# A change to a kernel

A Trainium2 kernel in Tile. Each change is traced through the code before it is run; then its result is given, and at the end why.

## The inputs

From the reference program:

~~~python
kernel_name = 'mk_gps_d4_gnn_r32_a7efb1'
~~~

The reference program's inputs, by name, type and shape:

~~~text
x: float32 [3125, 256]
src: int32 [50000]
dst: int32 [50000]
edge_attr_32: float32 [50000, 32]
edge_type_4: int32 [50000]
edge_weight: float32 [50000]
L0_gnn_self_W: float32 [256, 256]
L0_gnn_self_b: float32 [256]
L0_gnn_rel_W: float32 [4, 256, 256]
L0_mix_W_qk: float32 [2, 256, 256]
L0_mix_b_qk: float32 [2, 256]
L0_mix_W_v: float32 [256, 256]
L0_mix_b_v: float32 [256]
L0_mix_gamma: float32 [256]
L0_mix_beta: float32 [256]
L0_ffn_gate_w: float32 [256, 8]
L0_ffn_gate_b: float32 [8]
L0_ffn_w1: float32 [8, 256, 1024]
L0_ffn_b1: float32 [8, 1024]
L0_ffn_w2: float32 [8, 1024, 256]
L0_ffn_b2: float32 [8, 256]
L1_gnn_lin_W: float32 [256, 256]
L1_gnn_att_src: float32 [4, 64]
L1_gnn_att_dst: float32 [4, 64]
L1_gnn_lin_edge_W: float32 [256, 32]
L1_gnn_att_edge: float32 [4, 64]
L1_gnn_bias: float32 [256]
L1_mix_kln_weight: float32 [8, 1, 32]
L1_mix_kln_bias: float32 [8, 1, 32]
L1_mix_vln_weight: float32 [8, 1, 32]
L1_mix_vln_bias: float32 [8, 1, 32]
L1_ffn_Wr: float32 [256, 8]
L1_ffn_br: float32 [8]
L1_ffn_W1: float32 [8, 256, 512]
L1_ffn_b1: float32 [8, 512]
L1_ffn_W2: float32 [8, 512, 256]
L1_ffn_b2: float32 [8, 256]
L1_ffn_gamma: float32 [256]
L1_ffn_beta: float32 [256]
L2_gnn_W: float32 [256, 256]
L2_gnn_bias: float32 [256]
L2_gnn_gamma: float32 [256]
L2_gnn_beta: float32 [256]
L2_mix_t: float32 [4]
L2_mix_w_qkv: float32 [256, 384]
L2_mix_mem_kv: float32 [2, 4, 32, 4]
L2_mix_w_out: float32 [128, 256]
L2_mix_b_out: float32 [256]
L2_mix_g_out: float32 [256]
L2_mix_g_pre: float32 [256]
L2_ffn_router_w1: float32 [256, 128]
L2_ffn_router_b1: float32 [128]
L2_ffn_router_w2: float32 [128, 6]
L2_ffn_router_b2: float32 [6]
L2_ffn_expert_w1: float32 [6, 256, 256]
L2_ffn_expert_b1: float32 [6, 256]
L2_ffn_expert_w2: float32 [6, 256, 256]
L2_ffn_expert_b2: float32 [6, 256]
L2_ffn_expert_w3: float32 [6, 256, 256]
L2_ffn_expert_b3: float32 [6, 256]
L3_gnn_W_l: float32 [256, 256]
L3_gnn_b_l: float32 [256]
L3_gnn_W_r: float32 [256, 256]
L3_gnn_gamma: float32 [256]
L3_gnn_beta: float32 [256]
L3_mix_ln1_g: float32 [256]
L3_mix_ln1_b: float32 [256]
L3_mix_Wx: float32 [256, 256]
L3_mix_bx: float32 [256]
L3_mix_Wq: float32 [32, 4]
L3_mix_Wk: float32 [32, 4]
L3_mix_Wv: float32 [32, 32]
L3_mix_Wo: float32 [256, 256]
L3_mix_bo: float32 [256]
L3_mix_ln2_g: float32 [256]
L3_mix_ln2_b: float32 [256]
L3_mix_W1: float32 [256, 1024]
L3_mix_b1: float32 [1024]
L3_mix_W2: float32 [1024, 256]
L3_mix_b2: float32 [256]
L3_ffn_W_gat: float32 [256, 16]
L3_ffn_att_src: float32 [4, 4]
L3_ffn_att_dst: float32 [4, 4]
L3_ffn_b_gat: float32 [16]
L3_ffn_ln_gamma: float32 [16]
L3_ffn_ln_beta: float32 [16]
L3_ffn_W1: float32 [4, 256, 512]
L3_ffn_b1: float32 [4, 512]
L3_ffn_W2: float32 [4, 512, 256]
L3_ffn_b2: float32 [4, 256]
L3_ffn_edge_index: int32 [2, 32768]
~~~

## The kernel

This version passes the check below. Parts that the changes do not touch are left out, as marked.

~~~python
import numpy as np
import concourse.bass as bass
import concourse.tile as tile
from concourse import mybir
from concourse.masks import make_identity
F32 = mybir.dt.float32
BF16 = mybir.dt.bfloat16
I32 = mybir.dt.int32
AF = mybir.ActivationFunctionType
OP = mybir.AluOpType
AX = mybir.AxisListType
PSUM = bass.MemoryType.PSUM
ENGINES = [e for e in mybir.EngineType if e != mybir.EngineType.Unassigned]
DRAM = bass.MemoryType.DRAM
P = 128
N = 3125
T = 25
# ... lines 18 to 21 left out
C1 = -(-E1 // P)
E2 = 32768
C2 = E2 // P
# ... lines 25 to 31 left out
CAP = 489
AHEAD = 12
HALO = 40
CB = 16
RING = 35
T2 = 16
BIG = 2.0 ** 100
def rows(t):
# ... lines 40 to 45 stand in the diff
    for g in gens:
        for v in g:
            yield v
def drive(*gens):
    live = list(gens)
    while live:
        for g in list(live):
            for _ in range(g[1]):
# ... lines 54 to 58 left out
def beside(main, *others):
    for i, _ in enumerate(main):
# ... lines 61 to 67 left out
class Net:
    def __init__(self, tc, a, out):
# ... lines 70 to 72 left out
        self.one_hots = 8
        self.pump = None
    def ps(self, n=512, name="mm", parts=P):
        return self.psum.tile([P, 512], F32, name=name)[:parts, :n]
    def mm(self, out, pairs):
        last = len(pairs) - 1
        for i, (l, r) in enumerate(pairs):
            m = self.nc.tensor.matmul(out, l, r, start=(i == 0), stop=(i == last))
            if self.pump is not None:
                self.pump.after(m.ins, out.free_size())
    def evac(self, out, in_):
        self.flip ^= 1
        if self.flip:
            self.nc.scalar.copy(out, in_)
# ... lines 87 to 92 left out
    def rowb(self, pool, name, ap=None):
        ap = self.a[name] if ap is None else ap
        n = int(np.prod(ap.shape))
        return self.load(pool, "rb_" + name, bcast_rows(ap, n), [P, n])
    def row1(self, pool, name, ap=None):
        ap = self.a[name] if ap is None else ap
# ... lines 99 to 113 left out
    def ln_rows(self, pool, src, dst, name, n=T):
        mv, rs = self.stats(pool, src, n, name)
        for t in range(n):
            self.nc.vector.tensor_scalar(dst(t), src(t), mv[:, t, 0:1], rs[:, t:t + 1],
                                         op0=OP.subtract, op1=OP.mult)
    def transpose_group(self, src, dst, t0, n):
        for k in range(2):
# ... lines 121 to 124 left out
            self.evac(dst[:, k, t0 * P:(t0 + n) * P], p)
    def norm_tiles(self, t0, n):
# ... lines 127 to 132 left out
        for t in tl:
            nc.vector.tensor_scalar(self.xn[:, t, :], self.x[:, t, :], mv[:, t, 0:1], rs[:, t:t + 1],
                                    op0=OP.subtract, op1=OP.mult)
# ... lines 136 to 169 left out
        full = list(shape)
# ... lines 171 to 174 left out
        nc.vector.tensor_reduce(mx, s, axis=AX.X, op=OP.max)
        nc.vector.tensor_tensor(oh, s, mx[:, :, None].to_broadcast(full), op=OP.is_lt)
        nc.vector.scalar_tensor_tensor(oh, oh, float(e), iota, op0=OP.mult, op1=OP.add)
        nc.vector.tensor_reduce(ix, oh, axis=AX.X, op=OP.min)
# ... lines 179 to 201 left out
    def softmax_last(self, pool, s, full, name, scale=None):
# ... lines 203 to 205 left out
        nc.vector.tensor_reduce(m, s, axis=AX.X, op=OP.max)
        nc.vector.tensor_sub(s, s, b)
        nc.scalar.activation(s, s, AF.Exp)
        nc.vector.tensor_reduce(m, s, axis=AX.X, op=OP.add)
# ... lines 210 to 215 left out
        full = [P, T, e]
# ... lines 217 to 222 left out
    def block_mask(self, pool, name, parts, cols, pw, cw, c0=0):
# ... lines 224 to 228 left out
        base = pw * (c0 // cw)
# ... lines 230 to 234 left out
    def edges(self, pool, src, dst, nch, name):
# ... lines 236 to 240 left out
        g["dstf"] = pool.tile([P, nch], F32, name=name + "dstf")
        nc.vector.tensor_copy(g["dstf"], g["dst"])
# ... lines 243 to 245 left out
        self.nc.tensor.transpose(p, g["dstf"][:, c:c + 1].to_broadcast([P, P]), self.ident)
        return p
    def edge_rank(self, g, pool, deg=None):
# ... lines 249 to 251 left out
        if deg is not None:
            lo = pool.tile([P, n], I32, name="lo")
            hi = pool.tile([P, n], I32, name="hi")
            lof = pool.tile([P, n], F32, name="lof")
            hif = pool.tile([P, n], F32, name="hif")
            nc.vector.tensor_scalar(lo, g["dst"], 127, None, op0=OP.bitwise_and)
            nc.vector.tensor_scalar(hi, g["dst"], 7, None, op0=OP.logical_shift_right)
            nc.vector.tensor_copy(lof, lo)
            nc.vector.tensor_copy(hif, hi)
            pd = self.ps(T, name="acc")
        for c in range(n):
            p = self.dst_row(g, c)
            junk = pool.tile([P, P], F32, name="junk", bufs=3)
            nc.vector.scalar_tensor_tensor(junk, p, g["dstf"][:, c:c + 1], self.tri, op0=OP.is_equal,
                                           op1=OP.mult, accum_out=rank[:, c:c + 1])
            if deg is not None:
                l = pool.tile([P, P], BF16, name="ohl", bufs=3)
                h = pool.tile([P, T], BF16, name="ohh", bufs=3)
                nc.vector.tensor_scalar(l, self.iota_row, lof[:, c:c + 1], None, op0=OP.is_equal)
                nc.vector.tensor_scalar(h, self.iota_row[:, :T], hif[:, c:c + 1], None, op0=OP.is_equal)
                nc.tensor.matmul(pd, l, h, start=(c == 0), stop=(c == n - 1))
            yield
        if deg is not None:
            nc.vector.tensor_copy(deg, pd)
        nc.vector.tensor_scalar(rank, rank, 0.5, 8192.0, op0=OP.is_gt, op1=OP.mult)
        nc.vector.tensor_add(g["idx"], rank, g["dstf"])
    def gather(self, pool, name, table, idx, w, bufs):
        t = pool.tile([P, w], F32, name=name, bufs=bufs)
        self.nc.gpsimd.indirect_dma_start(out=t, out_offset=None, in_=table,
                                          in_offset=bass.IndirectOffsetOnAxis(ap=idx, axis=0))
        return t
    def scatter(self, table, idx, src, op=None):
        kw = {} if op is None else {"compute_op": op}
        return self.nc.gpsimd.indirect_dma_start(out=table, out_offset=bass.IndirectOffsetOnAxis(ap=idx, axis=0),
# ... lines 286 to 297 left out
    def zero_tables(self, name, n=NT):
        ts = []
        z = self.zeros[:, None, :].to_broadcast([P, T, D])
        for i in range(n):
            t = self.dram.tile([NP, D], F32, name=f"{name}{i}")
            self.nc.sync.dma_start(t.rearrange("(p a) f -> p a f", p=P), z)
            ts.append(t)
        return ts
    def seg_sum(self, pool, g, table, gidx, weight, ts):
        nc = self.nc
        n = g["n"]
        G, S = {}, {}
        for i in range(n + LAG + 1):
# ... lines 311 to 313 left out
            if 0 <= c < n:
                p = self.dst_row(g, c)
                e = pool.tile([P, P], F32, name="E", bufs=3)
                if weight is None:
                    nc.vector.tensor_scalar(e, p, g["dstf"][:, c:c + 1], None, op0=OP.is_equal)
                else:
                    nc.vector.tensor_scalar(e, p, g["dstf"][:, c:c + 1], weight[:, c:c + 1],
                                            op0=OP.is_equal, op1=OP.mult)
                pm = self.ps(D, name="g")
                nc.tensor.matmul(pm, e, G.pop(c), start=True, stop=True)
                S[c] = pool.tile([P, D], F32, name="S", bufs=NT + 2)
                nc.scalar.copy(S[c], pm)
            c -= 1
            if c >= 0:
                self.scatter(ts[c % NT], g["idx"][:, c:c + 1], S.pop(c), OP.add)
            yield
    def one_hot(self, pool, g, c, weight=None):
        ts = near(c, g["tiles"])
        w = len(ts) * P
        e = pool.tile([P, 2 * P], F32, name="E", bufs=self.one_hots)
        if weight is None:
            self.nc.vector.tensor_scalar(e[:, :w], self.iota2[:, :w], g["dl"][:, c:c + 1], None, op0=OP.is_equal)
        else:
            self.nc.vector.tensor_scalar(e[:, :w], self.iota2[:, :w], g["dl"][:, c:c + 1], weight[:, c:c + 1],
                                         op0=OP.is_equal, op1=OP.mult)
        return [(t, e[:, j * P:(j + 1) * P]) for j, t in enumerate(ts)]
    def to_tiles(self, pool, g, c, rows_c, A, w, close, weight=None):
        for t, e in self.one_hot(pool, g, c, weight):
            first = c == 0 or t not in near(c - 1, g["tiles"])
            last = c == g["n"] - 1 or t not in near(c + 1, g["tiles"])
            if first:
                A[t] = self.ps(w, name="seg")
# ... lines 346 to 351 stand in the diff
        w = D + count
        ring = [pool.tile([P, w], F32, name=f"G{i}") for i in range(ahead + 4)]
        if count:
            for r in ring:
                nc.vector.memset(r[:, D:], 1.0)
        A = {}
        for i in range(n + ahead):
            if i < n:
                nc.gpsimd.indirect_dma_start(out=ring[i % len(ring)][:, :D], out_offset=None, in_=table,
# ... lines 361 to 367 stand in the diff
        for i, t in enumerate(ts):
            v = t.rearrange("(t p) f -> p t f", p=P)[:, t0:t0 + n, :]
            if i == 0:
                nc.sync.dma_start(out, v)
            else:
                w = pool.tile([P, 5, D], F32, name="tsum", bufs=4)
                nc.sync.dma_start(w[:, :n], v)
                nc.vector.tensor_add(out, out, w[:, :n])
    def gat_tables(self, name, pool, proj, ss, sd, d):
# ... lines 377 to 394 left out
        ts = []
        for i in range(NTG):
            t = self.dram.tile([NP, w], F32, name=f"{name}acc{i}")
            nc.sync.dma_start(t.rearrange("(t p) f -> p t f", p=P), rest if i else first)
            ts.append(t)
        return src_t, ts
    def gat(self, pool, g, tables, d, eatt=None):
        nc = self.nc
        src_t, ts = tables
        n = g["n"]
        wp, wa = 4 * d + 4, 4 * (d + 1)
        full = [P, 4, d + 1]
        heads = lambda ap: ap.rearrange("p (h f) -> p h f", h=4)
        G, CUR, ATT, E, PEN, PA, MC, PM, S = ({} for _ in range(9))
        def scores(c):
            att = ATT[c] = pool.tile([P, 4], F32, name="att", bufs=4)
            nc.vector.tensor_add(att, G[c][:, 4 * d:], CUR[c][:, wa + 4:])
            if eatt is not None:
# ... lines 413 to 415 left out
            pa = PA[c] = self.ps(name="ga")
            for h in range(4):
                nc.tensor.transpose(pa[:, h * P:(h + 1) * P], att[:, h:h + 1].to_broadcast([P, P]), self.ident)
            e = E[c] = pool.tile([P, P], F32, name="E", bufs=3)
            nc.vector.tensor_scalar(e, pd, g["dstf"][:, c:c + 1], None, op0=OP.is_equal)
            pen = PEN[c] = pool.tile([P, P], F32, name="pen", bufs=3)
            nc.scalar.activation(pen, e, AF.Identity, bias=self.neg, scale=HI)
        def messages(c):
            am = pool.tile([P, 4, P], F32, name="am", bufs=2)
            nc.vector.tensor_tensor(am, heads(PA.pop(c)), PEN.pop(c)[:, None, :].to_broadcast([P, 4, P]), op=OP.add)
            mc = MC[c] = pool.tile([P, 4], F32, name="mc", bufs=4)
            nc.vector.tensor_reduce(mc, am, axis=AX.X, op=OP.max)
            att = ATT.pop(c)
# ... lines 429 to 431 left out
            nc.vector.tensor_mul(msg[:, :, :d], heads(G.pop(c)[:, :4 * d]),
                                 msg[:, :, d:d + 1].to_broadcast([P, 4, d]))
            pm = PM[c] = self.ps(wa, name="gm")
            nc.tensor.matmul(pm, E.pop(c), msg.rearrange("p h f -> p (h f)"), start=True, stop=True)
        def fold(c):
            cur, mc = CUR.pop(c), MC.pop(c)
            new = S[c] = pool.tile([P, wa + 8], F32, name="S", bufs=4)
            ab = pool.tile([P, 2, 4], F32, name="ab", bufs=3)
            nc.scalar.copy(new[:, wa + 4:], cur[:, wa + 4:])
# ... lines 441 to 446 left out
            nc.vector.tensor_mul(v, heads(PM.pop(c)), ab[:, 1, :, None].to_broadcast(full))
# ... lines 448 to 453 left out
        for i in range(n + LAG + 5):
# ... lines 455 to 457 left out
            if 0 <= c < n:
                CUR[c] = self.gather(pool, "cur", ts[c % NTG], g["dst"][:, c:c + 1], wa + 8, 8)
# ... lines 460 to 478 left out
        full = [P, n, 4, d + 1]
# ... lines 480 to 563 left out
    def rows_of(self, pool, pos, n, place):
        nc = self.nc
        ti = pool.tile([P, n], I32, name="so_ti")
        lo = pool.tile([P, n], F32, name="so_lo")
# ... lines 568 to 572 left out
        nc.vector.scalar_tensor_tensor(place, lo, float(n), pos, op0=OP.mult, op1=OP.add)
# ... lines 574 to 582 left out
    def by_source(self, pool, table):
# ... lines 584 to 587 left out
        g["dl"] = pool.tile([P, C1], F32, name="e3dl")
        nc.vector.tensor_copy(g["src"], v[:, :, 0])
        with self.tc.tile_pool(name="bs", bufs=1) as tmp:
            lo = self.first_nodes(tmp, self.sixteenths(tmp, "bs", 13))
            nc.vector.tensor_sub(g["dl"], v[:, :, 1], lo)
# ... lines 593 to 607 left out
    def first_edges(self, idx, deg):
        with self.tc.tile_pool(name="fe", bufs=1) as pool:
# ... lines 610 to 613 left out
    def breaks(self, pool, dlin, n):
# ... lines 615 to 622 left out
        with self.tc.tile_pool(name="br", bufs=1) as tmp:
# ... lines 624 to 643 left out
        ps = [self.ps(4 * per) for _ in range(4)]
# ... lines 645 to 653 left out
    def gat_near(self, pool, g, table, pre, pen, d, close):
# ... lines 655 to 658 left out
        ring = pool.tile([P, RING, 4, f], F32, name="ring")
# ... lines 660 to 662 left out
        def spans(c0, c1):
            while c0 < c1:
                e = min(c1, c0 - c0 % RING + RING)
                yield c0, e, ring[:, c0 % RING:c0 % RING + e - c0]
                c0 = e
        def batch(b):
            c0 = b * CB
            lo, hi = (c0 + 1 if b else 0), min(c0 + CB + 1, n)
            for s, e, r in spans(lo, hi):
                nc.vector.tensor_add(att[:, s + 1:e + 1, :], r[:, :, :, d + 1], pre[:, s:e, :])
            v = att[:, lo + 1:hi + 1, :]
            nc.vector.scalar_tensor_tensor(v, v, 0.2, v, op0=OP.mult, op1=OP.max)
            yield
            p = self.ps(P + 2 * HALO, name="ga", parts=4 * CB)
            for k, (o, w, i) in enumerate(((0, HALO, P - HALO), (HALO, P, 0), (HALO + P, HALO, 0))):
# ... lines 678 to 692 left out
            q = self.ps(8 * CB, name="ga")
# ... lines 694 to 702 left out
        A = {}
        live = []
        for i in range(n + late):
            if i < n:
                nc.gpsimd.indirect_dma_start(out=ring[:, i % RING].rearrange("p h f -> p (h f)"), out_offset=None,
                                             in_=table,
                                             in_offset=bass.IndirectOffsetOnAxis(ap=g["src"][:, i:i + 1], axis=0))
            for b in range(nb):
                if i == min(b * CB + CB, n - 1) + 8:
                    live.append(batch(b))
            for s in list(live):
                if next(s, self) is self:
                    live.remove(s)
            c = i - late
            if c >= 0:
# ... lines 718 to 724 stand in the diff
        f = d + 2
        full = [P, 4, d + 1]
        def close(t, acc):
            pr = pool.tile([P, 4, f], F32, name="self", bufs=2)
            nc.sync.dma_start(pr.rearrange("p h f -> p (h f)"), table[t * P:(t + 1) * P, :])
            s = acc.rearrange("p (h f) -> p h f", h=4)
            m = pool.tile([P, 4], F32, name="c_m", bufs=2)
            ab = pool.tile([P, 2, 4], F32, name="c_ab", bufs=2)
            nc.vector.tensor_scalar(ab[:, 0, :], s[:, :, d + 1], nodeg[:, t:t + 1], None, op0=OP.add)
            nc.vector.tensor_max(m, ab[:, 0, :], aself[:, t, :])
            nc.vector.tensor_sub(ab[:, 0, :], ab[:, 0, :], m)
            nc.vector.tensor_sub(ab[:, 1, :], aself[:, t, :], m)
            nc.scalar.activation(ab, ab, AF.Exp)
            o = pool.tile(full, F32, name="c_o", bufs=2)
            nc.vector.tensor_mul(o, s[:, :, :d + 1], ab[:, 0, :, None].to_broadcast(full))
            v = pr[:, :, :d + 1]
            nc.vector.tensor_mul(v, v, ab[:, 1, :, None].to_broadcast(full))
            nc.vector.tensor_add(o, o, v)
            rd = pool.tile([P, 4, 1], F32, name="c_r", bufs=2)
            nc.vector.tensor_scalar(rd, o[:, :, d:], eps, None, op0=OP.add)
            nc.vector.reciprocal(rd, rd)
            nc.vector.tensor_mul(o[:, :, :d], o[:, :, :d], rd.to_broadcast([P, 4, d]))
            out(t, o[:, :, :d])
        return close
    def linear_table(self, name, pool, w, bias=None):
        t_d = self.dram.tile([NP, D], F32, name=name)
        def fill(t0, n):
            for t in range(t0, t0 + n):
# ... lines 753 to 755 left out
                if bias is None:
# ... lines 757 to 761 left out
    def bn_relu_add(self, pool, h, gamma, beta):
        nc = self.nc
        full = [P, T, D]
        p = self.ps(D, name="acc")
# ... lines 766 to 770 left out
        p = self.ps(D, name="acc")
# ... lines 772 to 782 left out
    def bn_start(self, pool):
# ... lines 784 to 788 left out
        nc.gpsimd.memset(b["n"], float(P))
        nc.gpsimd.affine_select(b["n"], b["n"], pattern=[[0, 1]], base=T - 2, channel_multiplier=-1,
                                compare_op=OP.is_ge, fill=float(TAIL))
# ... lines 792 to 869 left out
    def l0_close(self, pool, closed):
# ... lines 871 to 873 left out
        def close(t, acc):
            deg, rd = self.deg[:, t:t + 1], self.rdeg[:, t:t + 1]
            nc.scalar.copy(deg, acc[:, D:])
            nc.vector.tensor_scalar(rd, deg, 1.0, None, op0=OP.max)
            nc.vector.reciprocal(rd, rd)
            s = pool.tile([P, D], F32, name="cs", bufs=2)
            nc.vector.scalar_tensor_tensor(s, acc[:, :D], rd, b, op0=OP.mult, op1=OP.add)
            p = self.ps(D)
            self.mm(p, [(self.tok(t, k), w[:, k, :]) for k in range(2)])
            nc.vector.tensor_add(s, s, p)
            nc.vector.scalar_tensor_tensor(self.x[:, t, :], s, 0.0, self.x[:, t, :], op0=OP.max, op1=OP.add)
            closed.add(t)
# ... lines 886 to 913 left out
            p = self.ps(D + 1, name="acc")
# ... lines 915 to 957 left out
    def l0_ffn(self, pool, lean=False, pr=None):
        nc, a = self.nc, self.a
        NE, FF = 8, 1024
        full = [P, T, NE]
# ... lines 962 to 975 left out
        before = self.ps(T * NE)
        nc.tensor.matmul(before, self.triu, ohf, start=True, stop=True)
# ... lines 978 to 992 left out
        nc.vector.tensor_reduce(pos, pre, axis=AX.X, op=OP.add)
        kept = pool.tile([P, T], F32, name="kept")
        nc.vector.tensor_scalar(kept, pos, float(CAP), None, op0=OP.is_lt)
        slot = pool.tile([P, T], F32, name="slot")
# ... lines 997 to 1000 left out
        nc.vector.scalar_tensor_tensor(wi, idx, float(CAP), slot, op0=OP.mult, op1=OP.add)
        nc.vector.tensor_scalar(slot, pos, float(CAP - 1), None, op0=OP.min)
        nc.vector.scalar_tensor_tensor(ri, idx, float(CAP), slot, op0=OP.mult, op1=OP.add)
# ... lines 1004 to 1010 left out
        for e in range(NE):
# ... lines 1012 to 1032 left out
            for i, (m0, m) in enumerate(mt):
# ... lines 1034 to 1037 left out
                if lean:
                    jk = pool.tile([P, D], F32, name="jk")
                    nc.vector.scalar_tensor_tensor(jk[:m], y[:m], 0.0, y[:m], op0=OP.mult, op1=OP.mult,
                                                   accum_out=inf[:m, 4 * e + i:4 * e + i + 1])
# ... lines 1042 to 1049 left out
        nc.vector.tensor_reduce(fin, inf, axis=AX.X, op=OP.add)
# ... lines 1051 to 1088 left out
        we = self.load(pool, "line", wtile(a["L1_gnn_lin_edge_W"]))
# ... lines 1090 to 1129 left out
        we = self.load(pool, "line", wtile(a["L1_gnn_lin_edge_W"]))
# ... lines 1131 to 1200 left out
        kv = [self.ps(P, name="acc"), self.ps(P, name="acc")]
# ... lines 1202 to 1256 left out
        full = [P, T * 8, 32]
# ... lines 1258 to 1276 left out
        kv = [self.ps(P, name="acc"), self.ps(P, name="acc")]
# ... lines 1278 to 1297 left out
    def l1_ffn(self, pool, after=None):
        nc, a = self.nc, self.a
        NE, FF = 8, 512
        full = [P, 1, NE]
# ... lines 1302 to 1307 left out
        nc.vector.tensor_reduce(mean, part, axis=AX.X, op=OP.add)
# ... lines 1309 to 1315 left out
        nc.vector.tensor_scalar(sc, rw, float(N), float(CAP), op0=OP.mult, op1=OP.max)
        nc.vector.reciprocal(sc, sc)
        nc.vector.tensor_scalar(sc, sc, float(CAP), None, op0=OP.mult)
# ... lines 1319 to 1391 left out
    def l2_mix(self, pool):
# ... lines 1393 to 1406 left out
        for t in range(T):
            junk = pool.tile([P, D], F32, name="junk")
# ... lines 1409 to 1421 left out
        nc.vector.tensor_reduce(mcol, mk, axis=AX.X, op=OP.max)
# ... lines 1423 to 1432 left out
        pc = self.ps(P, name="acc")
        psm = self.ps(1, name="acc")
# ... lines 1435 to 1450 left out
        for t0 in range(0, T, 4):
# ... lines 1452 to 1459 left out
            for i in range(n):
# ... lines 1461 to 1463 left out
                junk = pool.tile([P, D], F32, name="junk")
# ... lines 1465 to 1479 left out
    def l2_ffn(self, pool, after=None):
# ... lines 1481 to 1536 left out
    def l3_gnn_end(self, pool, ts):
# ... lines 1538 to 1544 left out
        for t0 in range(0, T, 5):
            self.table_sum(pool, ts, t0, 5, h[:, t0:t0 + 5, :])
            for t in range(t0, t0 + 5):
# ... lines 1548 to 1551 left out
                junk = pool.tile([P, D], F32, name="junk", bufs=2)
# ... lines 1553 to 1558 left out
    def l3_close(self, pool, own, bn):
        nc = self.nc
        def close(t, acc):
            h = pool.tile([P, D], F32, name="c_h", bufs=3)
            s = pool.tile([P, 1], F32, name="c_s", bufs=2)
            nc.sync.dma_start(h, own[t * P:(t + 1) * P, :])
            nc.vector.scalar_tensor_tensor(h, acc, self.rdeg[:, t:t + 1], h, op0=OP.mult, op1=OP.add)
            j = pool.tile([P, D], F32, name="c_j")
            nc.scalar.activation(j, h, AF.Square, accum_out=s)
            nc.scalar.activation(s, s, AF.Sqrt)
            nc.vector.tensor_scalar(s, s, 1e-12, None, op0=OP.max)
            nc.vector.reciprocal(s, s)
            nc.vector.tensor_scalar(h, h, s, None, op0=OP.mult)
            self.bn_tile(bn, t, h)
        return close
    def l3_mix(self, pool, hT=None):
# ... lines 1575 to 1598 left out
        with self.tc.tile_pool(name="att3", bufs=1) as pool_a:
# ... lines 1600 to 1635 left out
            pk = self.ps(D, name="acc", parts=32)
            psm = self.ps(1, name="acc", parts=32)
# ... lines 1638 to 1676 left out
        with self.tc.tile_pool(name="mlp3", bufs=1) as pool_m:
# ... lines 1678 to 1696 left out
        full = [P, T, 16]
# ... lines 1698 to 1715 left out
        full = [P, T, 16]
# ... lines 1717 to 1759 left out
    def route_lists(self, pool):
        nc, a = self.nc, self.a
        rec = pool.tile([P, C2, 2], F32, name="rec4")
        place = pool.tile([P, C2], I32, name="place4")
        with self.tc.tile_pool(name="rl", bufs=1) as tmp:
# ... lines 1765 to 1767 left out
    def route_places(self, pool, place):
        nc = self.nc
        G = 4
        n, per = C2, 32
        dst = self.load(pool, "r_dst", self.a["dst2"], dtype=I32)
        ka = self.bits(pool, dst, "r_a", None, 127)
        kt = self.bits(pool, dst, "r_t", 7)
        by = pool.tile([P, 2, T2, n], BF16, name="r_by")
        hi, lo = by[:, 0], by[:, 1]
# ... lines 1777 to 1786 left out
        def tiles(c0, w):
            oh = pool.tile([P, per, T2], BF16, name="r_oht", bufs=2)[:, :w]
            nc.vector.tensor_tensor(oh, self.iota2[:, None, :T2].to_broadcast([P, w, T2]),
                                    kt[:, c0:c0 + w, None].to_broadcast([P, w, T2]), op=OP.is_equal)
            return oh
        def within(g):
            oh = pool.tile([P, G, P], BF16, name="r_oha", bufs=2)
            nc.vector.tensor_tensor(oh, ioa, ka[:, g * G:(g + 1) * G, None].to_broadcast([P, G, P]), op=OP.is_equal)
            return oh
        for c0 in range(0, n, per):
            oht = tiles(c0, per)
            p = self.ps(per * T2, name="acc")
            for g in range(c0 // G, (c0 + per) // G):
                oha = within(g)
                for j in range(G):
                    k = g * G + j - c0
                    nc.tensor.matmul(p[:, k * T2:(k + 1) * T2], oha[:, j, :], oht[:, k, :], start=True, stop=True)
                yield
            nc.scalar.copy(lo[:, :, c0:c0 + per], p.rearrange("p (c t) -> p t c", t=T2))
        nc.vector.memset(self.deg2, 0.0)
        nc.vector.tensor_reduce(self.deg2[:, :T2], lo, axis=AX.X, op=OP.add)
        base = self.starts(pool, self.deg2[:, :T2], T2)
        one = pool.tile([P, n], BF16, name="r_one")
        nc.vector.memset(one, 1.0)
        for t in range(T2):
# ... lines 1812 to 1815 left out
            nc.vector.tensor_tensor_scan(w[:, 1:], one[:, 1:], lo[:, t, :n - 1], 0.0, OP.mult, OP.add)
            nc.vector.tensor_scalar(wi, w, base[:, t:t + 1], None, op0=OP.add)
            nc.vector.tensor_scalar(wl, wi, 255, None, op0=OP.bitwise_and)
            nc.vector.tensor_copy(lo[:, t, :], wl)
            nc.vector.tensor_sub(hi[:, t, :], wi, wl)
            yield
        per //= 2
        for c0 in range(0, n, per):
            oht = tiles(c0, per)
            q = self.ps(per * 2 * T2, name="acc")
            for g in range(c0 // G, (c0 + per) // G):
# ... lines 1827 to 1830 left out
                nc.vector.tensor_scalar(at, b, self.iop, None, op0=OP.is_equal)
                for j in range(G):
                    c = g * G + j
                    nc.vector.scalar_tensor_tensor(m[:, j, :], b[:, j, :], ka[:, c:c + 1], self.triu16,
                                                   op0=OP.is_equal, op1=OP.mult)
                yield
                for j in range(G):
                    c = g * G + j
                    k = c - c0
                    v = q[:, k * 2 * T2:(k + 1) * 2 * T2]
                    nc.tensor.matmul(v, at[:, j, :], by[:, :, :, c], start=True, stop=False)
                    nc.tensor.matmul(v[:, T2:], m[:, j, :], oht[:, k, :], start=False, stop=True)
            sel = pool.tile([P, per, 2 * T2], F32, name="r_sel", bufs=2)
            nc.vector.tensor_tensor(sel.rearrange("p c (b t) -> p c b t", b=2),
                                    q.rearrange("p (c b t) -> p c b t", b=2, t=T2),
                                    oht[:, :, None, :].to_broadcast([P, per, 2, T2]), op=OP.mult)
            nc.vector.tensor_reduce(pos[:, c0:c0 + per], sel, axis=AX.X, op=OP.add)
        self.rows_of(pool, pos, n, place)
        nc.vector.tensor_scalar(kt, kt, T2 - 0.5, 65536.0, op0=OP.is_gt, op1=OP.mult)
        nc.vector.tensor_add(place, place, kt)
        nc.vector.tensor_reduce(self.beyond, kt, axis=AX.X, op=OP.add)
    def route_check(self, pool, table, ok):
        nc = self.nc
        rec = self.load_all(pool, "rec6", table, 2)
        bad = pool.tile([P, 5], F32, name="rc_b")
        nc.vector.memset(bad, 0.0)
        nc.vector.tensor_copy(bad[:, 4:5], self.beyond)
        dst = pool.tile([P, C2], F32, name="rc_d")
# ... lines 1859 to 1871 stand in the diff
        rec = self.load_all(pool, "rec7", table, 2)
        g = {"n": C2, "tiles": T2}
# ... lines 1874 to 1880 stand in the diff
        p = self.ps(T * 16)
        for t in range(T):
            self.mm(p[:, t * 16:(t + 1) * 16], [(self.tok(t, k), w[:, k, :]) for k in range(2)])
        nc.vector.tensor_copy(h, p.rearrange("p (t f) -> p t f", f=16))
        s = []
        for n in ("src", "dst"):
            at = self.rowb(pool, "L3_ffn_att_" + n)
# ... lines 1888 to 1890 left out
            nc.vector.tensor_reduce(r.rearrange("p t h -> p (t h)"),
                                    m.rearrange("p t (h e) -> p (t h) e", e=4), axis=AX.X, op=OP.add)
# ... lines 1893 to 1895 left out
        for t0, t1 in ((0, T2), (T2, T)):
# ... lines 1897 to 1908 left out
        for t in range(T2):
            self.scatter_apart(seed.name, seed, sidx[:, t:t + 1], s[1][:, t, :])
        aself = keep.tile([P, T, 4], F32, name="aself")
        nc.vector.tensor_add(aself, s[0], s[1])
        nc.vector.scalar_tensor_tensor(aself, aself, 0.2, aself, op0=OP.mult, op1=OP.max)
        gin = keep.tile([P, T, 16], F32, name="gin")
        nc.vector.tensor_copy(gin[:, T2:], h[:, T2:])
        pre = keep.tile([P, C2, 4], F32, name="pre")
        self.spread(pool, pre, seed, penc)
        return g, rows_d, aself, gin, pre
    def l3_gates(self, pool, gin, par, r, t0, n):
        nc = self.nc
        full = [P, n, 16]
# ... lines 1922 to 1926 left out
        nc.vector.tensor_reduce(m, o, axis=AX.X, op=OP.add)
# ... lines 1928 to 1930 left out
        nc.vector.tensor_reduce(s, sq, axis=AX.X, op=OP.add)
# ... lines 1932 to 1936 left out
        nc.vector.tensor_reduce(sc, o.rearrange("p t (h e) -> p t e h", e=4), axis=AX.X, op=OP.add)
# ... lines 1938 to 1940 left out
        for k in range(2):
            mx, o1, i1 = tl([], f"g_mx{k}"), tl([4], f"g_oh{k}"), tl([], f"g_ix{k}")
            nc.vector.tensor_reduce(mx, sc, axis=AX.X, op=OP.max)
            nc.vector.tensor_tensor(o1, sc, mx[:, :, None].to_broadcast(fe), op=OP.is_lt)
            nc.vector.scalar_tensor_tensor(o1, o1, 4.0, par["iota"][:, :n], op0=OP.mult, op1=OP.add)
            nc.vector.tensor_reduce(i1, o1, axis=AX.X, op=OP.min)
            nc.vector.tensor_tensor(o1, par["iota"][:, :n], i1[:, :, None].to_broadcast(fe), op=OP.is_equal)
# ... lines 1948 to 1996 left out
    def tail_regular(self, sorted_r):
        nc, tc, a = self.nc, self.tc, self.a
        tp = lambda name: tc.tile_pool(name=name, bufs=1)
        with tp("g3") as gp, tp("ffn3") as fp, Banks(self, mm=4, ga=2, seg=2):
            nodeg = gp.tile([P, T], F32, name="nodeg")
            nc.vector.tensor_scalar(nodeg, self.deg2, 0.5, -BIG, op0=OP.is_lt, op1=OP.mult)
# ... lines 2003 to 2005 left out
            pen, penc = self.breaks(gp, self.dlin2, C2)
# ... lines 2007 to 2021 left out
            close = self.gat_close(gp, rows_d, 4, aself, nodeg, 1e-16, out)
            drive((self.gat_near(gp, g, rows_d, pre, pen, 4, close), 4), (experts, 3))
    def tail_general(self):
        nc, tc, a = self.nc, self.tc, self.a
        tp = lambda name: tc.tile_pool(name=name, bufs=1)
        plain = dict(mm=6, acc=2)
        att = dict(mm=2, g=2, ga=2, gm=2)
        with Banks(self, **att), tp("g3") as gp:
            g2 = self.edges(gp, a["src2"], a["dst2"], C2, "e2")
            g2["idx"] = gp.tile([P, C2], I32, name="e2idx")
# ... lines 2032 to 2036 left out
        with Banks(self, **plain), tp("ffn3") as p:
            self.l3_ffn_end(p, tabs[1])
    def destinations(self, pool):
        self.g["dst"] = self.load(pool, "e1dst", self.a["dst"], dtype=I32)
        self.g["dstf"] = pool.tile([P, C1], F32, name="e1dstf")
        self.nc.vector.tensor_copy(self.g["dstf"], self.g["dst"])
    def bits(self, pool, nodes, name, shift, mask=None):
        n = nodes.shape[1]
        i = pool.tile([P, n], I32, name=name + "_i")
        f = pool.tile([P, n], F32, name=name)
        if mask is None:
            self.nc.vector.tensor_scalar(i, nodes, shift, None, op0=OP.logical_shift_right)
        else:
            self.nc.vector.tensor_scalar(i, nodes, mask, None, op0=OP.bitwise_and)
        self.nc.vector.tensor_copy(f, i)
        return f
    def sixteenths(self, pool, name, base, n=C1):
        i = pool.tile([P, n], I32, name=name + "_i")
        f = pool.tile([P, n], F32, name=name)
        self.nc.gpsimd.iota(i, pattern=[[1, n]], base=base, channel_multiplier=0)
        self.nc.vector.tensor_scalar(i, i, 4, None, op0=OP.logical_shift_right)
        self.nc.vector.tensor_copy(f, i)
        return f
    def first_nodes(self, pool, lim):
        v = pool.tile([P, lim.shape[1]], F32, name="lo128")
# ... lines 2062 to 2067 stand in the diff
        dc = pool.tile([per, 4, P], F32, name="od_dc")
        edge = pool.tile([1, lin_size(n) - n * P], F32, name="od_e")
        nc.vector.memset(edge[:, :HALO], -1.0)
        nc.vector.memset(edge[:, HALO:], 8000.0)
        nc.sync.dma_start(dlin[:, :HALO], edge[:, :HALO])
        nc.sync.dma_start(dlin[:, HALO + n * P:], edge[:, HALO:])
        p = self.ps(4 * P, parts=per)
        for q in range(4):
            m = min(per, n - per * q)
            nc.tensor.transpose(p[:m, q * P:(q + 1) * P], dstf[:, q * per:q * per + m], self.ident)
# ... lines 2078 to 2083 left out
        nc.vector.scalar_tensor_tensor(jk, mine, 0.0, dh[:, :, HALO - 1:P + HALO - 1], op0=OP.add, op1=OP.is_lt,
                                       accum_out=bad[:per, 0:1])
        nc.vector.tensor_tensor(jk, mine, dh[:, :, :P], op=OP.is_equal)
        nc.vector.scalar_tensor_tensor(jk, mine, float(N), jk, op0=OP.is_lt, op1=OP.mult, accum_out=bad[:per, 1:2])
    def uneven(self, pool, base, nk, bad):
# ... lines 2089 to 2091 left out
        nc.vector.tensor_add(even, even, base)
        nc.vector.tensor_mul(even, even, even)
        nc.vector.tensor_scalar(even, even, 384.0 * 384.0, None, op0=OP.is_gt)
        nc.vector.tensor_reduce(bad, even, axis=AX.X, op=OP.add)
    def none_bad(self, pool, bad, ok):
        nc = self.nc
        p = self.ps(bad.shape[1])
        nc.tensor.matmul(p, self.ones, bad, start=True, stop=True)
        tot = pool.tile([P, 1], F32, name="nb_s")
        nc.vector.tensor_reduce(tot, p, axis=AX.X, op=OP.add)
        nc.vector.tensor_scalar(ok, tot, 0.5, None, op0=OP.is_lt)
    def value(self, ok):
        return self.nc.values_load(ok[0:1, 0:1], engines=ENGINES, min_val=0, max_val=1,
                                   skip_runtime_bounds_check_because="a comparison gives 0 or 1")
    def regular(self, pool, g):
# ... lines 2107 to 2119 stand in the diff
        self.counts(pool, self.bits(pool, g["src"], "rg_k", 7), C1, T, self.sbase)
# ... lines 2121 to 2128 stand in the diff
        g = self.g
        with tc.tile_pool(name="keepf", bufs=1) as keep, tc.tile_pool(name="dramf", bufs=1, space=DRAM) as dram:
            self.dram = dram
# ... lines 2132 to 2138 stand in the diff
            pr0, gate0 = self.l0_gate(keep)
            order = tp("order")
            op = order.__enter__()
            place = op.tile([P, C1], I32, name="place")
            rec = op.tile([P, C1, 3], F32, name="rec")
            with tp("gl0") as gp, Banks(self, **sums):
                gi = gp.tile([P, C1], I32, name="gi")
                closed = set()
                with tp("set0") as sp:
                    ty = self.load(sp, "type", a["type"], dtype=I32)
                    nc.vector.scalar_tensor_tensor(gi, g["src"], 4.0, ty, op0=OP.mult, op1=OP.add)
                    nc.scalar.copy(rec[:, :, 2], self.load(sp, "weight", a["weight"]))
                    dst = self.load(sp, "dst", a["dst"], dtype=I32)
                    nc.scalar.copy(rec[:, :, 0], dst)
                    nc.scalar.copy(rec[:, :, 1], g["src"])
                    skey = self.bits(sp, g["src"], "skey", 7)
                    for _ in self.sort_places(sp, skey, C1, T, self.sbase, place, 200):
                        pass
                with tp("mix0") as mp:
                    drive((self.seg_near(gp, g, self.h_tab, gi, self.l0_close(gp, closed), True), 3),
                          (self.l0_mix(mp), 1), (self.norm_after(closed, self.mixed, then=gate0), 1))
            with Banks(self, **plain):
                sorted_e = dram.tile([P * C1, 3], F32, name="by_src")
                send = self.send(sorted_e, place, rec, C1)
# ... lines 2163 to 2168 left out
            with tp("att1") as gp:
                closed, self.mixed = set(), set()
                pre = gp.tile([P, 4 * EG, 4], F32, name="pre")
                nodeg = gp.tile([P, T], F32, name="nodeg")
                nc.vector.tensor_scalar(nodeg, self.deg, 0.5, -BIG, op0=OP.is_lt, op1=OP.mult)
                pen, penc = self.breaks(gp, self.dlin, C1)
                self.one_hots = 4
                with Banks(self, **plain), tp("set1") as p:
                    table, aself, vb = self.l1_near_setup(gp, p, pre, penc)
                def add_x(t, o):
# ... lines 2179 to 2185 stand in the diff
            with Banks(self, **plain):
                route = tp("route")
                rec4, place4 = self.route_lists(route.__enter__())
                by_dst = dram.tile([P * C2, 2], F32, name="by_dst")
                nc.sync.dma_start(by_dst.rearrange("(p c) f -> p (c f)", p=P).rearrange("p (k f) -> p k f", k=2),
                                  self.zeros[:, None, :].to_broadcast([P, 2, D]))
                self.dlin2 = dram.tile([1, lin_size(C2)], F32, name="dlin2")
                send4 = self.send(by_dst, place4, rec4, C2)
# ... lines 2194 to 2206 left out
            self.one_hots = 8
            norms = dict(mm=3, acc=2, seg=2, bn=1)
            with Banks(self, **norms), tp("bn2") as bp:
                with tp("gl2") as gp:
# ... lines 2211 to 2213 left out
                    def close2(t, acc):
                        h = gp.tile([P, D], F32, name="c_h", bufs=3)
                        nc.vector.tensor_add(h, acc, b)
                        self.bn_tile(bn, t, h)
                    with tp("mix2") as mp:
                        drive((self.seg_near(gp, gr, tab, gr["src"], close2, weight=wgt), 3), (self.l2_mix(mp), 1))
# ... lines 2220 to 2222 left out
            with Banks(self, **plain):
                with tp("set3") as sp, tp("ffn2") as p:
                    tab, fill3 = self.linear_table("tab3", sp, self.load(sp, "wl", wtile(a["L3_gnn_W_lT"])))
                    own, fill_own = self.linear_table("self3", sp, self.load(sp, "wr", wtile(a["L3_gnn_W_rT"])),
# ... lines 2227 to 2241 left out
            with Banks(self, **norms), tp("bn3") as bp:
                with tp("gl3") as gp:
                    bn = self.bn_start(gp)
                    with tp("mix3") as mp:
                        drive((self.seg_near(gp, g, tab, g["src"], self.l3_close(gp, own, bn)), 2),
                              (self.l3_mix(mp, self.xnT), 1))
# ... lines 2248 to 2254 left out
    def general(self):
        nc, tc, a = self.nc, self.tc, self.a
        g = self.g
        with tc.tile_pool(name="keepg", bufs=1) as keep, tc.tile_pool(name="dramg", bufs=1, space=DRAM) as dram:
            self.dram = dram
            wgt = self.load(keep, "wgt", a["weight"])
            self.destinations(keep)
            g["idx"] = keep.tile([P, C1], I32, name="e1idx")
            self.eatt = keep.tile([P, C1, 4], F32, name="eatt")
            tp = lambda name: tc.tile_pool(name=name, bufs=1)
            plain = dict(mm=6, acc=2)
            edges = dict(mm=3, acc=2, g=3)
            att = dict(mm=2, g=2, ga=2, gm=2)
            acc0 = self.zero_tables("acc0_")
            with Banks(self, **edges):
                with tp("gl0") as gp:
                    gi = gp.tile([P, C1], I32, name="gi")
# ... lines 2272 to 2328 left out
    def build(self):
        nc, tc, a = self.nc, self.tc, self.a
        with tc.tile_pool(name="keep", bufs=1) as keep, tc.tile_pool(name="dramk", bufs=1, space=DRAM) as dramk:
# ... lines 2332 to 2340 left out
            self.ln = (keep.tile([P, T, 6], F32, name="ln_st"), keep.tile([P, T, 2], F32, name="ln_mv"),
                       keep.tile([P, T], F32, name="ln_rs"))
# ... lines 2343 to 2345 left out
            with Banks(self, mm=6), tc.tile_pool(name="reg", bufs=1) as p:
# ... lines 2347 to 2359 left out
    def constants(self, pool):
# ... lines 2361 to 2387 left out
        self.iota2 = pool.tile([P, 2 * P], F32, name="iota_row")
        with self.tc.tile_pool(name="cst", bufs=1) as tmp:
# ... lines 2390 to 2392 left out
        self.iota_row = self.iota2[:, :P]
# ... lines 2394 to 2404 left out
class Banks:
    def __init__(self, net, **bufs):
        self.net, self.bufs = net, bufs
        assert sum(bufs.values()) <= 8
    def __enter__(self):
        self.ctx = self.net.tc.tile_pool(name="psum", bufs=1, space=PSUM)
        self.pool = self.ctx.__enter__()
        self.net.psum = self
        return self
    def __exit__(self, *e):
        self.net.psum = None
        return self.ctx.__exit__(*e)
    def tile(self, shape, dtype, name):
        return self.pool.tile(shape, dtype, name=name, bufs=self.bufs[name])
# ... lines 2419 to 2477 left out
~~~

## The check

Each version is built for the chip and then run in the instruction-level simulator with its race detector on. The run must end, and the outputs must be finite and agree with the reference within bounds. A version can fail by a data race, a semaphore race, a deadlock, NaN or inf, wrong values, a read of memory that it has not written, or a refusal by the build. The simulator fills memory that was never written with NaN and refuses most reads of bytes that still belong to an earlier tile. Tile gives a tile its slot at its first write; tiles of one tag take their slots in the order in which the code first writes them, while other ready work may be reordered; a deadlock over slots is found when the kernel is built. The race detector takes semaphore waits and drains, with what follows from them, as order. Queue order serves between TensorE's matmuls and transposes, except in the row-tile case below; on another engine it does not order a compute instruction's write after an earlier compute instruction's read, whatever the distance. It also counts as data races, when nothing orders them, two engines on one PSUM bank and 32-partition quadrant, reads included; two matmuls from different row tiles of one tiling mode into one bank and quadrant; and two Pool instructions in which different Q7 cores both read or both write the same 16 partitions, the cores being counted from each operand's start partition. A wait on an engine's compute instruction covers its earlier compute instructions. Most reads of SBUF or PSUM bytes last written under another tensor's name are refused, padding included.

## Change 1, to the kernel above

~~~diff
--- before.py
+++ after.py
@@ -40,6 +40,9 @@
     return TAIL if t == T - 1 else P
 def near(c, nt=T):
     return range(max(0, (c - 3) >> 4), min(nt - 1, (c + 3) >> 4) + 1)
+def window(c, nt=T):
+    ts = near(c, nt)
+    return ts[0] + ts[-1]
 def lin_size(n):
     return HALO + -(-n // CB) * CB * P + HALO
 def chain(*gens):
@@ -346,6 +349,36 @@
             self.nc.tensor.matmul(A[t], e, rows_c, start=first, stop=last)
             if last:
                 close(t, A.pop(t))
+    def to_windows(self, pool, g, c, rows_c, A, w, close):
+        nc, nt = self.nc, g["tiles"]
+        k = window(c, nt)
+        t = k // 2
+        e = pool.tile([P, P], F32, name="E", bufs=self.one_hots)
+        nc.vector.tensor_scalar(e, self.iota_row, g["dl"][:, c:c + 1], None, op0=OP.is_equal)
+        if c == 0 or window(c - 1, nt) != k:
+            A["sum"] = self.ps(w, name="seg")
+        last = c == g["n"] - 1 or window(c + 1, nt) != k
+        nc.tensor.matmul(A["sum"], e, rows_c, start=(c == 0 or window(c - 1, nt) != k), stop=last)
+        if not last:
+            return
+        acc = A.pop("sum")
+        if k % 2 == 0:
+            A["own"] = pool.tile([P, w], F32, name="W_own", bufs=2)
+            nc.scalar.copy(A["own"], acc)
+        else:
+            if t == 0:
+                A["side"] = pool.tile([P, w], F32, name="W_side", bufs=2)
+                nc.vector.memset(A["side"][:64], 0.0)
+            side, A["side"] = A["side"], pool.tile([P, w], F32, name="W_side", bufs=2)
+            nc.scalar.copy(side[64:], acc[:64])
+            nc.scalar.copy(A["side"][:64], acc[64:])
+            own = A.pop("own")
+            nc.vector.tensor_add(own, own, side)
+            close(t, own)
+        if k == 2 * (nt - 1):
+            own = A.pop("own")
+            nc.vector.tensor_add(own[:64], own[:64], A.pop("side")[:64])
+            close(t, own)
     def seg_near(self, pool, g, table, gidx, close, count=False, ahead=AHEAD, weight=None):
         nc = self.nc
         n = g["n"]
@@ -361,7 +394,10 @@
                                              in_offset=bass.IndirectOffsetOnAxis(ap=gidx[:, i:i + 1], axis=0))
             c = i - ahead
             if c >= 0:
-                self.to_tiles(pool, g, c, ring[c % len(ring)], A, w, close, weight)
+                if weight is None:
+                    self.to_windows(pool, g, c, ring[c % len(ring)], A, w, close)
+                else:
+                    self.to_tiles(pool, g, c, ring[c % len(ring)], A, w, close, weight)
             yield
     def table_sum(self, pool, ts, t0, n, out):
         nc = self.nc
@@ -718,7 +754,7 @@
                 r = ring[:, c % RING]
                 nc.vector.tensor_mul(r[:, :, :d + 1], r[:, :, :d + 1],
                                      ex[:, c, :, None].to_broadcast([P, 4, d + 1]))
-                self.to_tiles(pool, g, c, r.rearrange("p h f -> p (h f)"), A, 4 * f, close)
+                self.to_windows(pool, g, c, r.rearrange("p h f -> p (h f)"), A, 4 * f, close)
             yield
     def gat_close(self, pool, table, d, aself, nodeg, eps, out):
         nc = self.nc
@@ -1859,13 +1895,8 @@
         far = pool.tile([P, C2], F32, name="rc_f")
         nc.vector.tensor_copy(dst, rec[:, :, 1])
         self.ordered(pool, dst, C2, self.dlin2, bad[:, 0:2])
-        lo = self.first_nodes(pool, self.sixteenths(pool, "rc13", 13, C2))
-        hi = self.first_nodes(pool, self.sixteenths(pool, "rc19", 20, C2))
-        nc.vector.tensor_tensor(far, dst, lo, op=OP.is_lt)
-        nc.vector.tensor_reduce(bad[:, 2:3], far, axis=AX.X, op=OP.add)
-        nc.vector.tensor_scalar(hi, hi, 128.0, float(T2 * P), op0=OP.add, op1=OP.min)
-        nc.vector.tensor_tensor(far, dst, hi, op=OP.is_ge)
-        nc.vector.tensor_reduce(bad[:, 3:4], far, axis=AX.X, op=OP.add)
+        nc.vector.tensor_sub(dst, dst, self.windows(pool, "rc", C2, T2))
+        self.outside(dst, far, bad[:, 2:4])
         self.none_bad(pool, bad, ok)
     def l3_near_setup(self, keep, pool, table, penc):
         nc, a = self.nc, self.a
@@ -1874,7 +1905,7 @@
         g["src"] = keep.tile([P, C2], I32, name="e2src")
         g["dl"] = keep.tile([P, C2], F32, name="e2dl")
         nc.vector.tensor_copy(g["src"], rec[:, :, 0])
-        nc.vector.tensor_sub(g["dl"], rec[:, :, 1], self.first_nodes(pool, self.sixteenths(pool, "ns", 13, C2)))
+        nc.vector.tensor_sub(g["dl"], rec[:, :, 1], self.windows(pool, "ns", C2, T2))
         w = self.load(pool, "wg", wtile(a["L3_ffn_W_gat"]))
         full = [P, T, 16]
         h = pool.tile(full, F32, name="h")
@@ -2062,6 +2093,17 @@
         self.nc.vector.tensor_scalar(lim, lim, 1.0, 1.0, op0=OP.max, op1=OP.subtract)
         self.nc.vector.tensor_scalar(v, lim, 128.0, None, op0=OP.mult)
         return v
+    def windows(self, pool, name, n, nt):
+        a = self.sixteenths(pool, name + "_wa", 13, n)
+        b = self.sixteenths(pool, name + "_wb", 3, n)
+        self.nc.vector.tensor_scalar(a, a, 1.0, 1.0, op0=OP.max, op1=OP.subtract)
+        self.nc.vector.scalar_tensor_tensor(a, b, float(nt - 1), a, op0=OP.min, op1=OP.add)
+        self.nc.vector.tensor_scalar(a, a, 64.0, None, op0=OP.mult)
+        return a
+    def outside(self, dl, junk, bad):
+        for k, (lim, op) in enumerate(((-0.5, OP.is_lt), (P - 0.5, OP.is_gt))):
+            self.nc.vector.tensor_scalar(junk, dl, lim, None, op0=op)
+            self.nc.vector.tensor_reduce(bad[:, k:k + 1], junk, axis=AX.X, op=OP.add)
     def ordered(self, pool, dstf, n, dlin, bad):
         nc = self.nc
         per = -(-n // 4)
@@ -2107,13 +2149,12 @@
         nc = self.nc
         full = [P, C1]
         self.destinations(pool)
-        lim = [self.sixteenths(pool, f"rg_{base}", base) for base in (13, 3)]
-        tf = self.bits(pool, g["dst"], "rg_t", 7)
         junk = pool.tile(full, F32, name="rg_j")
         bad = pool.tile([P, 5], F32, name="rg_b")
         nc.vector.memset(bad, 0.0)
-        nc.vector.scalar_tensor_tensor(junk, tf, 1.0, lim[0], op0=OP.add, op1=OP.is_lt, accum_out=bad[:, 0:1])
-        nc.vector.scalar_tensor_tensor(junk, tf, 0.0, lim[1], op0=OP.add, op1=OP.is_gt, accum_out=bad[:, 1:2])
+        g["dl"] = self.keep.tile(full, F32, name="e1dl")
+        nc.vector.tensor_sub(g["dl"], g["dstf"], self.windows(pool, "rg", C1, T))
+        self.outside(g["dl"], junk, bad[:, 0:2])
         self.dlin = self.dramk.tile([1, lin_size(C1)], F32, name="dlin")
         self.ordered(pool, g["dstf"], C1, self.dlin, bad[:, 2:4])
         self.sbase = self.keep.tile([P, T], F32, name="sbase")
@@ -2121,8 +2162,6 @@
         self.uneven(pool, self.sbase, T, bad[:, 4:5])
         ok = pool.tile([P, 1], I32, name="rg_ok")
         self.none_bad(pool, bad, ok)
-        g["dl"] = self.keep.tile(full, F32, name="e1dl")
-        nc.vector.tensor_sub(g["dl"], g["dstf"], self.first_nodes(pool, lim[0]))
         return self.value(ok)
     def fast(self):
         nc, tc, a = self.nc, self.tc, self.a
@@ -2132,7 +2171,7 @@
             tp = lambda name: tc.tile_pool(name=name, bufs=1)
             plain = dict(mm=6, acc=2)
             edges = dict(mm=3, acc=2, g=3)
-            sums = dict(mm=3, acc=2, seg=3)
+            sums = dict(mm=4, acc=2, seg=2)
             self.deg2 = keep.tile([P, T], F32, name="deg2")
             ok4 = keep.tile([P, 1], I32, name="ok4")
             self.beyond = keep.tile([P, 1], F32, name="beyond")
@@ -2179,7 +2218,7 @@
                     v = self.x[:, t, :].rearrange("p (h f) -> p h f", h=4)
                     nc.vector.tensor_add(v, v, o)
                     closed.add(t)
-                with Banks(self, mm=1, acc=2, ga=2, seg=3), tp("mix1") as mp:
+                with Banks(self, mm=2, acc=2, ga=2, seg=2), tp("mix1") as mp:
                     close = self.gat_close(gp, table, 64, aself, nodeg, 1e-12, add_x)
                     drive((self.gat_near(gp, g, table, pre, pen, 64, close), 4), (self.l1_mix_lean(mp), 1),
                           (self.norm_after(closed, self.mixed), 1), (self.l1_edge_scores(mp, pre, vb), 2))
~~~

### Trace

1. The hunks in order.
 - `window(c, nt)`: new helper, first plus last index of `near`.
 - `to_windows`: tag `E` at [P, P], one `seg` bank per window, new tags `W_own` and `W_side` with `bufs=2` each.
 - `seg_near`: picks `to_windows` when `weight is None`.
 - `gat_near`: always `to_windows`, width `4 * f`.
 - `route_check`, `l3_near_setup`: base from `windows(..., C2, T2)`; `dst` rewritten in place; `bad[:, 2:4]` from `outside`.
 - `windows`, `outside`: new [P, n] arithmetic.
 - `regular`: `g["dl"]` written early, from `windows(pool, "rg", C1, T)`; `bad[:, 0:2]` from `outside`.
 - `sums` becomes mm=4, acc=2, seg=2; the layer 1 `Banks` becomes mm=2, acc=2, ga=2, seg=2.

2. Does the base computed on chip equal 64 times `window`? `near` starts at max(0, (c-3)>>4). `windows` has a = (c+13)>>4, then max 1, minus 1: the same number. b = (c+3)>>4, then min nt-1: the end of `near`. For c=0: a=0→1→0, b=0, base 0, k=0. For c=12: 25>>4=1→0, 15>>4=0, k=0. For c=13: 26>>4=1→0, 16>>4=1, k=1, base 64. For c=18: 31>>4=1→0, 21>>4=1, k=1. For c=19: 32>>4=2→1, 22>>4=1, k=2, base 128. For c=255 with nt=16: 268>>4=16→15, 258>>4=16→15, k=30, base 1920. The two agree at every edge tried.

3. Are the operands legal? `scalar_tensor_tensor(a, b, float(nt - 1), a, op0=OP.min, op1=OP.add)` has the output equal to one input element for element, both at partition 0 in SBUF. `sixteenths` ends in an F32 tile, and the names `_wa` and `_wb` give distinct tags, so a and b are both live without a slot conflict. All values are small integers, exact in fp32.

4. Can the new test reject good data or accept bad data? An accepted edge has dl between 0 and 127, so exactly one column of the [P, P] one-hot matches. A rejected graph takes the general path. Even windows are whole tiles: for k=2, c=19..28 must lie in nodes 128..255, the same limit that `near` gave. For k=1 the limit is nodes 64..191, narrower than two tiles; the steady pace of 8 nodes a chunk puts c=13..18 at nodes 104..151, leaving 40 on each side. Acceptance is therefore about as likely as before, and neither branch gives a wrong sum.

5. The window loop by hand. k=0, c=0..12: matmuls start at c=0 and stop at c=12; `A["own"]` receives all 128 rows. k=1, c=13..18: t=0, the first side tile's `[:64]` is zeroed, a second side tile is made; `nc.scalar.copy(side[64:], acc[:64])` puts nodes 64..127 in rows 64..127; `A["side"][:64]` takes nodes 128..191 minus 128 = rows 0..63 of tile 1. `own + side` is tile 0 complete. k=2 fills tile 1's own; k=3 adds rows 64..127 to the side carrying rows 0..63. The indices are right.

6. Does the last trip close everything? With nt=16, k=29 covers c=253-16..242, that is c=237..242, giving `close(14)`. k=30 covers c=243..255, copies own, then meets `k == 2 * (nt - 1)`, adds `own[:64]` and the side's `[:64]`, and closes 15. Rows 64..127 of that final side tile are never written and never read. For nt=25 the last even window is 48, beginning at c=387; the exact C1 depends on E1, which is left out, but the old code also needed the last chunk to reach tile 24.

7. Closing times: tile t used to close at the last c with t in `near`, c=16t+18; now at the end of window 2t+1, also c=16t+18. The work hung on `closed` sees the same trip numbers.

8. Could the tags deadlock? At k=1 side0 and side1 take both `W_side` slots. At k=3 side2's first write needs side0's slot, whose last reader is the add at k=1, earlier and independent of side2. `W_own` of tile 2 needs tile 0's slot, freed after `close(0)`, again earlier. `seg` with two banks: window k+2 waits for the copies of window k only, since one window accumulates at a time. No cycle forms.

9. PSUM. The sums are 4+2+2=8 and 2+2+2+2=8, so the assert holds. The widths are D+1, D and 4f; with D=256 and d=64 these are 257, 256 and 264 fp32, under 512. Each accumulation owns its bank, with `start` on its first matmul, as the Trainium skill's PSUM page requires of a zero region. The two ACT reads and the next PE write of that bank are ordered by tile dependencies. The window matmuls all contract over 128 rows, so row tiles do not arise among them.

10. The partition shift: the copy reads PSUM partitions 0..63 and writes SBUF 64..127. Each operand takes its own start address and one channel count, as the SBUF page of the Trainium skill describes. The reverse copy is alike. The vector adds have both SBUF inputs starting at partition 0, so the quadrant hazard does not arise. Uses in `close` now read SBUF: `acc[:, D:]`, `s[:, :, d + 1]` and so on are all plain AP slices of [P, w].

11. Does linear addition preserve the attention maximum in column d+1? The old path summed that column by matmul over every chunk touching the tile; the new one sums the same contributions window by window and adds. A zero contribution stays zero, so the result matches up to fp32 order.

12. Stale meaning of `dl`: `by_source` keeps `lo` from `first_nodes`, and its user passes `weight=wgt`, which still goes to `to_tiles` with `iota2`. That pair is consistent. Layer 2 keeps seg=2 as before. Whether left-out code reads `self.g["dl"]` elsewhere cannot be seen.

13. `route_check`: `dst` is overwritten after `ordered`; its earlier reads are tracked, so the write waits. `bad` is zeroed in full before its columns are filled. In `regular`, `self.keep` already serves `sbase`, and `g["dstf"]` is made by `destinations` first.

14. Space. gl0: E falls 8×512=4096 bytes, the new tiles add 4×1056=4224: +128. gl3: 4×1024 against 4096: nil. att1: E falls 4×512=2048, the tiles add 4×1056=4224: +2176. g3 shrinks. The att1 total cannot be formed from the printed lines, so a refusal there remains only a possibility.

15. Weighing: no certain fault was found. The riskiest new access is the carried `W_side` tile read whole by `tensor_add(own, own, side)`; it is closed by the memset or the previous window's copy for rows 0..63 and by `side[64:]` for the rest. The remaining risks are att1 space and an unseen reader of `dl`. The forecast is that it passes.

Verdict before the run: it passes the check (chance of passing: 80 in 100).

### Result

The version passed the check. It also gave the right result on a Trainium2 chip.

## Why change 1 passed

A near version deadlocked:

~~~text
DeadlockException: Deadlock detected!
Tile rg_b_567 (needed by I-570, InstTensorCopy from kernel.py::2089) is waiting for a slot of tag 'rg_b' (without tag= or offset=, a tile's tag is its name) of pool 'reg' (bufs=1); all of that tag's slots are held by rg_b_558.
If the tiles on a line above must be live at the same time, raise bufs= for their tag or give some of them another tag.
  line 2513, in kernel: with tile.TileContext(nc) as tc:
~~~

From that version to this one:

~~~diff
--- before.py
+++ after.py
@@ -2095,6 +2095,6 @@
         return v
     def windows(self, pool, name, n, nt):
-        a = self.sixteenths(pool, name + "_a", 13, n)
-        b = self.sixteenths(pool, name + "_b", 3, n)
+        a = self.sixteenths(pool, name + "_wa", 13, n)
+        b = self.sixteenths(pool, name + "_wb", 3, n)
         self.nc.vector.tensor_scalar(a, a, 1.0, 1.0, op0=OP.max, op1=OP.subtract)
         self.nc.vector.scalar_tensor_tensor(a, b, float(nt - 1), a, op0=OP.min, op1=OP.add)
~~~

The easiest place to break is a name. `sixteenths` makes its result with `f = pool.tile([P, n], F32, name=name)`, and without a tag the name is the tag, as the message states. `regular` already holds `bad = pool.tile([P, 5], F32, name="rg_b")` in the same pool, zeroed by `memset` before `self.windows(pool, "rg", C1, T)` runs.

The near version passed `name + "_b"`, so the base "rg" produced a second tile of tag `rg_b`. With bufs=1 the slot was held by `rg_b_558`, which fits `bad`. `rg_b_567` fits `f`, whose first write is `self.nc.vector.tensor_copy(f, i)`, the InstTensorCopy named.

`bad` is still needed afterwards: `outside`, `ordered` and `uneven` write it and `none_bad` reads it. Its `outside` columns depend on the very `windows` result that waits for the slot, so neither side can proceed.

This version's `name + "_wb"` gives `rg_wb`, which no printed line uses in that pool. `route_check` has the same trap, `name="rc_b"` with the base "rc" (likely the next collision, not run); `rc_wb` avoids it too. The numerical path holds because `windows` and `window` give the same base at the chunk edges, and the chip run agreed.

The trace in hindsight. The forecast was right. The window bounds, closing chunks, bank sums and byte counts recount as stated. Steps 2, 5 and 6 carry the values: the one-hot base and the half-tile sums agree.

The slot risk shown by the near version was touched only in step 3, "the names `_wa` and `_wb` give distinct tags". That is true, but it compared a with b and not with `rg_b` or `rc_b`, so the trace never tested the trap that these names avoid. Step 8 looked for slot deadlocks in `W_own`, `W_side` and `seg` alone.

Steps 6, 9, 12 and 14 lean on left-out lines (C1, D, readers of `dl`, att1 space); the pass settles the space doubt and shows no harmful reader of `dl`.

To carry over. When a helper builds tile names from a caller's prefix, expand each name at every call and compare it with the live tiles of the same one-buffer pool, since without a tag the name is the slot's tag.
